# A change to a kernel

A Trainium2 kernel in raw Bass. Each change is traced through the code before it is run; then its result is given, and at the end why.

## The kernel

This version passes the check below. Parts that the changes do not touch are left out, as marked.

~~~python
from contextlib import ExitStack
import concourse.bass as bass
from concourse import mybir
ALU = mybir.AluOpType
ACT = mybir.ActivationFunctionType
F32 = mybir.dt.float32
BF16 = mybir.dt.bfloat16
I32 = mybir.dt.int32
P = 128
D = 128
H = 4
C = D // H
HC = C + 1
GATW = H * HC
BIG = 1.5e38
NEG_SLOPE, GAT_EPS = 0.2, 1e-16
LN_EPS, BN_EPS, STD_EPS, PNA_DELTA = 1e-5, 1e-5, 1e-30, 2.5
MEAN0, GAT, PNA, MEAN1, MEAN2 = "mean0", "gat", "pna", "mean1", "mean2"
KINDS = [MEAN0, GAT, GAT, GAT, PNA, MEAN1, MEAN2]
GAT_FIRST, PNA_PASS, OUT_PASS = 1, 4, 6
NORMED = [0, 1, 4, 5]
SLOTS = 4
ROWS_SLOTS = 2
class Pass:
    def __init__(self, number, kind, lane, before):
        self.number, self.kind = number, kind
        self.steps = 7 if kind == PNA else 14
        self.groups = lane // self.steps
        self.rounds = self.groups // SLOTS
        self.table_w = H * HC + 2 * H if kind == GAT else D
        self.step_w = {PNA: 3 * D, GAT: self.table_w}.get(kind, D)
        self.gather_at = D if kind == PNA else 0
        self.state_w = {PNA: 4 * D, GAT: GATW + H}.get(kind, D)
        self.ops = 1 if kind in (MEAN0, MEAN1, MEAN2) else 2
        self.updates = self.groups * self.steps * self.ops
        b = before
        self.gathers0 = b.gathers0 + b.rounds * b.steps * 16 if b else 0
        self.groups0 = b.groups0 + b.groups if b else 0
        self.steps0 = (b.steps0 + b.updates if b else 0) + 1
        self.rows0 = b.rows0 + b.groups // ROWS_SLOTS * 16 if b else 0
        self.small0 = b.small0 + (12 * b.groups if b.kind == GAT else 0) if b else 0
        self.exps0 = b.exps0 + (b.groups if b.kind == GAT else 0) if b else 0
    def gathered(self, rnd):
        return self.gathers0 + self.steps * 16 + rnd * (self.steps * 16)
    def updated(self, rnd, s):
        n = self.steps * self.ops
        return rnd * (SLOTS * n) + (self.steps0 + (s + 1) * n)
def build(nc, x, src, dst, W0, b0, Ws, Wd, att_s, att_d, gat_b, M_w, M_b, U_w, U_b, gamma, beta,
          W1n, W1r, b1, W2n, W2r, b2, out):
    N, E = x.shape[0], src.shape[0]
    NT = 25
    NP = N // NT
    NN = P * NT
    LANE = 784
    EP = P * LANE
    LAST_LANE = E - (P - 1) * LANE
    HI = NN // P
    assert N == NP * NT and NP <= P and 0 < LAST_LANE <= LANE and LANE % (14 * SLOTS) == 0
    passes = []
    for n, kind in enumerate(KINDS):
        passes.append(Pass(n, kind, LANE, passes[-1] if passes else None))
    GMAX = max(SLOTS * p.steps * p.step_w for p in passes)
    RMAX = max(ROWS_SLOTS * p.steps * p.state_w for p in passes)
    TW = max(p.table_w for p in passes)
    with ExitStack() as ctx:
        def sb(name, shape, dt=F32):
            return ctx.enter_context(nc.sbuf_tensor(name, shape, dt))
        def ps(name, shape):
            return ctx.enter_context(nc.psum_tensor(name, shape, F32))
        def sem(name):
            return ctx.enter_context(nc.semaphore(name))
        table_d = {w: nc.dram_tensor(f"table{w}", (NN, w), F32).ap() for w in {p.table_w for p in passes}}
        rows_d = {w: nc.dram_tensor(f"rows{w}", (EP, w), F32).ap() for w in {p.state_w for p in passes}}
        start_ad_d = nc.dram_tensor("start_ad", (EP + NN, H), F32).ap()
        degree_d = nc.dram_tensor("degree", (NN,), F32).ap()
        start_d = nc.dram_tensor("start", (NN,), F32).ap()
        last_d = nc.dram_tensor("last", (NN,), F32).ap()
        xt = sb("xt", [P, NT, D])
        hT = sb("hT", [P, NT, P])
        root = sb("root", [P, NT, D])
        ring = sb("ring", [P, GMAX + RMAX])
        side = sb("side", [P, max(LANE * H, NT * (GATW + H))])
        pick = sb("pick", [P, NN])
        src_i = sb("src_i", [P, LANE], I32)
        dst_i = sb("dst_i", [P, LANE], I32)
        lo_hi = sb("lo_hi", [P, 2, LANE])
        keep = sb("keep", [P, 2, LANE])
        fresh = sb("fresh", [P, LANE])
        src_win = sb("src_win", [P, SLOTS, 14], I32)
        keep_win = sb("keep_win", [P, SLOTS, 2, 14])
        onehot = sb("onehot", [P, 2, 14, P + HI], BF16)
        iota_lo = sb("iota_lo", [P, P])
        zeros_b = sb("zeros_b", [P, P], BF16)
        ident = sb("ident", [P, P])
        ones = sb("ones", [P, P])
        before = sb("before", [P, P])
        lane_last = sb("lane_last", [P, 2])
        node_id = sb("node_id", [P, NT])
        same = sb("same", [P, 2, P])
        dlast = sb("dlast", [P, 2, P])
        dfirst_i = sb("dfirst_i", [P, 1], I32)
        hist = sb("hist", [HI, P])
        deg = sb("deg", [P, NT])
# ... lines 104 to 106 left out
        has = sb("has", [P, NT])
# ... lines 108 to 110 left out
        amp = sb("amp", [P, NT])
# ... lines 112 to 128 left out
        lane_x = sb("lane_x", [P, 4, P])
        lane_s = sb("lane_s", [P, 4, P])
        lane_e = sb("lane_e", [P, 2, P])
        Z = sb("Z", [P, 4 * D])
        sm = sb("sm", [P, 3, NT, 2 * H])
        rden = sb("rden", [P, NT, H])
        aggT = sb("aggT", [P, 2, 4 * P])
        bn = sb("bn", [P, 3, D])
        psT = [ps(f"psT{i}", [P, 512]) for i in range(2)]
        psY = [ps(f"psY{i}", [P, 512]) for i in range(2)]
        psL = ps("psL", [P, 512])
        psZ = ps("psZ", [P, 512])
        psH = ps("psH", [P, 512])
        psS = ps("psS", [P, 512])
# ... lines 143 to 145 left out
        w_d = flat[:, 16 * D:19 * D].rearrange("p (l d) -> p l d", d=D)
        att_sb = flat[:, 19 * D:25 * D].rearrange("p (a l d) -> p a l d", l=3, d=D)
        part_i = ring[:, 0:LANE].bitcast(I32)
        def gathered_rows(p, s):
            n = p.steps * p.step_w
            return ring[:, s * n:(s + 1) * n].rearrange("p (k w) -> p k w", w=p.step_w)
        def state_rows(p, r):
            n = p.steps * p.state_w
            return ring[:, GMAX + r * n:GMAX + (r + 1) * n].rearrange("p (k w) -> p k w", w=p.state_w)
        def ytab(p):
            return ring[:, 0:NT * p.table_w].rearrange("p (t w) -> p t w", w=p.table_w)
        u = ring[:, NT * TW:NT * (TW + D)].rearrange("p (t w) -> p t w", w=D)
        bc_start = ring[:, 3400:3400 + NN]
        bc_last = ring[:, 3400 + NN:3400 + 2 * NN]
        assert 3400 + 2 * NN <= GMAX
        def ends(p):
            return ring[:, 0:NT * p.state_w].rearrange("p (t w) -> p t w", w=p.state_w)
        def pick_t(t):
            return pick[:].rearrange("q (p t) -> q t p", t=NT)[:, t, :]
        ad_lane = side[:, 0:LANE * H].rearrange("p (j h) -> p j h", h=H)
# ... lines 166 to 168 left out
        src_in, dst_in, x_in = sem("src_in"), sem("dst_in"), sem("x_in")
        w_in = sem("w_in")
        zero_in = sem("zero_in")
        const_rdy = sem("const_rdy")
# ... lines 173 to 181 left out
        y_ps, y_rdy = sem("y_ps"), sem("y_rdy")
        table_out = sem("table_out")
        ad_scattered = sem("ad_scattered")
        ad_in, ad_first_in = sem("ad_in"), sem("ad_first_in")
        gathered = [sem(f"gathered{s}") for s in range(SLOTS)]
        gate = sem("gate")
        src_rdy, keep_rdy = sem("src_rdy"), sem("keep_rdy")
        updated = sem("updated")
        small = sem("small")
        exp_in, exp_rdy = sem("exp_in"), sem("exp_rdy")
        sq_rdy = sem("sq_rdy")
        rows_out = [sem(f"rows_out{r}") for r in range(ROWS_SLOTS)]
        onehot_rdy, counted = sem("onehot_rdy"), sem("counted")
# ... lines 195 to 228 left out
        def _(sp):
# ... lines 230 to 233 left out
            sp.wait_ge(cleared, 2)
            sp.dma_start(src_i[0:P - 1, :], src[0:(P - 1) * LANE].rearrange("(p j) -> p j", j=LANE)).then_inc(src_in, 16)
            sp.dma_start(src_i[P - 1:P, 0:LAST_LANE],
                         src[(P - 1) * LANE:E].rearrange("(a j) -> a j", a=1)).then_inc(src_in, 16)
            sp.wait_ge(cleared, 3)
            sp.dma_start(xt[0:NP, :, :], x.rearrange("(p t) d -> p t d", t=NT)).then_inc(x_in, 16)
            for to, frm in loads:
                sp.dma_start(to, frm).then_inc(w_in, 16)
            sp.wait_ge(cleared, 4)
            sp.dma_start(start_ad_d[0:EP, :].rearrange("(p j) h -> p (j h)", p=P),
                         side[:, 0:LANE * H]).then_inc(zero_in, 16)
            for p in passes:
                sp.wait_ge(y_rdy, 2 * NT * (p.number + 1))
                sp.dma_start(table_d[p.table_w].rearrange("(p t) w -> p t w", t=NT), ytab(p)).then_inc(table_out, 16)
                if p.kind == GAT:
                    sp.wait_ge(ad_scattered, 16 * NT * (p.number - GAT_FIRST + 1))
                    sp.dma_start(ad_lane, start_ad_d[0:EP, :].rearrange("(p j) h -> p j h", p=P)).then_inc(ad_in, 16)
                lanes = rows_d[p.state_w].rearrange("(p j) w -> p j w", j=LANE)
                def store(rnd):
                    for s in range(SLOTS):
                        sp.wait_ge(updated, p.updated(rnd, s))
                        sp.dma_start(lanes[:, bass.ds(rnd * (SLOTS * p.steps) + s * p.steps, p.steps), :],
                                     state_rows(p, s % ROWS_SLOTS)).then_inc(rows_out[s % ROWS_SLOTS], 16)
                with sp.Fori(0, p.rounds, 1) as rnd:
                    store(rnd)
                if p.number == 0:
                    sp.wait_ge(hist_rdy, 1)
                    sp.dma_start(degree_d.rearrange("(a b) -> a b", b=P), hist[:]).then_inc(hist_out, 16)
                    sp.wait_ge(hist_out, 16)
# ... lines 263 to 266 left out
                    sp.wait_ge(seg_out, 32)
                    sp.dma_start(bc_start, start_d.partition_broadcast(P)).then_inc(seg_in, 16)
                    sp.dma_start(bc_last, last_d.partition_broadcast(P)).then_inc(seg_in, 16)
            sp.wait_ge(done, 1)
            sp.dma_start(out.rearrange("(p t) d -> p t d", t=NT), xt[0:NP, :, :]).then_inc(stored, 16)
# ... lines 272 to 277 left out
        def _(pool):
# ... lines 279 to 291 left out
            for p in passes:
                g = p.number - GAT_FIRST
                if p.kind == GAT:
# ... lines 295 to 298 left out
                    for t in range(NT):
                        pool.indirect_dma_start(out=start_ad_d, out_offset=bass.IndirectOffsetOnAxis(
                            ap=start_i[:, t:t + 1], axis=0), in_=ytab(p)[:, t, GATW + H:GATW + 2 * H],
                            in_offset=None).then_inc(ad_scattered, 16)
                pool.wait_ge(table_out, 16 * (p.number + 1))
                table = table_d[p.table_w]
                if p.kind == GAT:
                    pool.indirect_dma_start(out=ad_first[:, 0:p.table_w], out_offset=None, in_=table,
                                            in_offset=bass.IndirectOffsetOnAxis(ap=dfirst_i[:, 0:1], axis=0)
                                            ).then_inc(ad_first_in, 16)
                    pool.wait_ge(ad_scattered, 16 * NT * (g + 1))
                def gather(rnd):
                    for s in range(SLOTS):
                        pool.wait_ge(src_rdy, rnd * SLOTS + (p.groups0 + s + 1))
                        if type(rnd) is not int:
                            pool.sem_inc(gate, 1)
                        if type(rnd) is not int or rnd > 0:
                            pool.wait_ge(updated, p.updated(rnd - 1, s))
                            if type(rnd) is not int:
                                pool.sem_inc(gate, 1)
                        rows = gathered_rows(p, s)
                        for k in range(p.steps):
                            pool.indirect_dma_start(
                                out=rows[:, k, p.gather_at:p.gather_at + p.table_w], out_offset=None, in_=table,
                                in_offset=bass.IndirectOffsetOnAxis(ap=src_win[:, s, k:k + 1], axis=0)
                            ).then_inc(gathered[s], 16)
                gather(0)
                with pool.Fori(1, p.rounds, 1) as rnd:
                    gather(rnd)
                pool.wait_ge(index_rdy, 2)
                for r in range(ROWS_SLOTS):
                    pool.wait_ge(rows_out[r], p.rows0 + p.groups // ROWS_SLOTS * 16)
                pool.wait_ge(laneT_ps, p.number + 1)
                for t in range(NT):
                    pool.indirect_dma_start(out=ends(p)[:, t, :], out_offset=None, in_=rows_d[p.state_w],
# ... lines 334 to 336 left out
        def _(act):
# ... lines 338 to 340 left out
            for p in passes:
                if p.number in NORMED:
                    norm += 1
                    act.wait_ge(var_rdy, norm)
                    nc.scalar.activation(rstd[:], mv[:, :, 1], ACT.Sqrt, bias=eps[:, 0:1]).then_inc(std_rdy, 1)
                for b in range(7):
                    k = min(4, NT - 4 * b)
                    act.wait_ge(hT_ps, 7 * p.number + b + 1)
                    nc.scalar.activation(hT[:, 4 * b:4 * b + k, :],
                                         psT[b % 2][:, 0:k * P].rearrange("f (t n) -> f t n", n=P),
                                         ACT.Relu).then_inc(hT_rdy, 1)
                def window(rnd, s):
                    at = bass.ds(rnd * (SLOTS * p.steps) + s * p.steps, p.steps)
                    z = s % SLOTS
                    nc.scalar.copy(src_win[:, z, 0:p.steps], src_i[:, at]).then_inc(src_rdy, 1)
                    nc.scalar.copy(keep_win[:, z, :, 0:p.steps], keep[:, :, at]).then_inc(keep_rdy, 1)
                def group(rnd, s, final):
                    if not (final and s >= SLOTS - 2):
                        if type(rnd) is not int or rnd > 0 or s >= 2:
                            act.wait_ge(gathered[(s - 2) % SLOTS], p.gathered(rnd if s >= 2 else rnd - 1))
                            act.wait_ge(updated, p.updated(rnd, s - 2))
                        window(rnd, s + 2)
                    if p.kind == GAT:
                        act.wait_ge(small, rnd * (12 * SLOTS) + (p.small0 + 12 * s + 9))
                        nc.scalar.activation(cw_b[:], d_b[:], ACT.Exp).then_inc(exp_rdy, 1)
                    if p.kind == PNA:
                        rows = gathered_rows(p, s)
                        act.wait_ge(gathered[s], p.gathered(rnd))
                        nc.scalar.activation(rows[:, :, 0:D], rows[:, :, D:2 * D], ACT.Square).then_inc(sq_rdy, 1)
                        nc.scalar.mul(rows[:, :, 2 * D:3 * D], rows[:, :, D:2 * D], -1.0).then_inc(sq_rdy, 1)
                if p.number:
                    act.wait_ge(updated, p.steps0 - 1)
                window(0, 0)
                window(0, 1)
                for s in range(SLOTS):
                    group(0, s, False)
                with act.Fori(1, p.rounds - 1, 1) as rnd:
                    for s in range(SLOTS):
# ... lines 379 to 381 left out
                if p.number == 0:
                    act.wait_ge(ln_in, 1)
                    nc.scalar.activation(amp[:], deg[:], ACT.Ln, bias=1.0).then_inc(ln_rdy, 1)
                if p.kind == GAT:
                    g = p.number - GAT_FIRST
# ... lines 387 to 402 left out
        def _(pe):
            pe.wait_ge(const_rdy, 5)
            pe.wait_ge(w_in, 16 * len(loads))
            for b in range(4):
                if b >= 2:
                    pe.wait_ge(wT_rdy, b - 1)
                for k in range(4):
                    ins = nc.tensor.transpose(psT[b % 2][:, k * P:(k + 1) * P], w_raw[:, 4 * b + k, :], ident[:])
                ins.then_inc(wT_ps, 1)
            pe.wait_ge(dl_rdy, 1)
            nc.tensor.transpose(psL[:, 0:P], dlast[:, 0, :], ident[:]).then_inc(dl_ps, 1)
            pe.wait_ge(wT_rdy, 4)
            for p in passes:
                g = p.number - GAT_FIRST
                pe.wait_ge(u_rdy, p.number + 1)
                for b in range(7):
                    if b >= 2:
                        pe.wait_ge(hT_rdy, 7 * p.number + b - 1)
                    for t in range(4 * b, min(4 * b + 4, NT)):
                        ins = nc.tensor.transpose(psT[b % 2][:, (t % 4) * P:(t % 4 + 1) * P], u[:, t, :], ident[:])
# ... lines 423 to 425 left out
                for t in range(NT):
                    pe.wait_ge(hT_rdy, 7 * p.number + t // 4 + 1)
                    if t >= 2:
                        pe.wait_ge(y_rdy, 2 * NT * p.number + 2 * (t - 1))
                    nc.tensor.matmul(psY[t % 2][:, 0:w.shape[1]], hT[:, t, :], w, start=True, stop=True).then_inc(y_ps, 1)
                if p.number == 0:
                    pe.wait_ge(cleared, 5)
                    nc.tensor.matmul(psH[0:HI, 0:P], zeros_b[:, 0:HI], zeros_b[:], start=True, stop=False,
                                     skip_group_check=True)
                    def count(rnd):
                        for s in range(SLOTS):
                            pe.wait_ge(onehot_rdy, rnd * (2 * SLOTS) + 2 * (s + 1))
                            for k in range(p.steps):
                                ins = nc.tensor.matmul(psH[0:HI, 0:P], onehot[:, s % 2, k, P:P + HI],
                                                       onehot[:, s % 2, k, 0:P], start=False, stop=False,
                                                       skip_group_check=True)
                            ins.then_inc(counted, 1)
                    with pe.Fori(0, p.rounds, 1) as rnd:
                        count(rnd)
                    nc.tensor.matmul(psH[0:HI, 0:P], zeros_b[:, 0:HI], zeros_b[:], start=False, stop=True,
                                     skip_group_check=True).then_inc(counted, 1)
                    pe.wait_ge(sums_rdy, 1)
                    nc.tensor.matmul(psS[:, 0:1], before[:], tmp[:, 0, NT - 1:NT], start=True, stop=True).then_inc(base_ps, 1)
                    pe.wait_ge(pick_rdy, 1)
                    for t in range(NT):
                        ins = nc.tensor.matmul(psS[:, 32 + t:33 + t], pick_t(t), ones[:, 0:1], start=True, stop=True)
                    ins.then_inc(cross_ps, 1)
                parts = {GAT: 3, PNA: 4}.get(p.kind, 1)
                if p.kind == GAT:
                    pe.wait_ge(laneL_rdy, 3 * (g + 1))
                else:
                    pe.wait_ge(updated, p.updated(p.rounds - 1, SLOTS - 1))
# ... lines 458 to 503 left out
        def _(dve):
            v = nc.vector
            chain = [0]
            def link(ins):
                chain[0] += 1
                ins.then_inc(dve_chain, 1)
                dve.wait_ge(dve_chain, chain[0])
            def over_heads(a, n):
                return a.unsqueeze(len(a.shape)).broadcast_to(list(a.shape) + [n])
            def over_feats(a):
                return a.unsqueeze(2).broadcast_to([P, NT, D])
            def over_tiles(a):
                return a.unsqueeze(1).broadcast_to([P, NT, D])
# ... lines 517 to 548 left out
                for n in range(3):
                    link(v.reduce_sum(w_att[:, n, D + H * k:D + H * (k + 1)],
                                      att_sb[:, k, n, :].rearrange("p (h c) -> p h c", h=H), mybir.AxisListType.X))
            dve.wait_ge(x_in, 16)
            norm = 0
            for p in passes:
                g = p.number - GAT_FIRST
                if p.number in NORMED:
# ... lines 557 to 569 left out
                y = ytab(p)
                if p.kind == GAT:
                    link(v.memset(y[:, :, C:GATW:HC], 1.0))
                for t in range(NT):
                    dve.wait_ge(y_ps, NT * p.number + t + 1)
                    pt = psY[t % 2]
                    if p.kind == GAT:
                        v.tensor_copy(y[:, t, 0:GATW].rearrange("p (h c) -> p h c", h=H)[:, :, 0:C],
                                      pt[:, 0:D].rearrange("p (h c) -> p h c", h=H)).then_inc(y_rdy, 1)
                        v.tensor_copy(y[:, t, GATW:GATW + 2 * H], pt[:, D:D + 2 * H]).then_inc(y_rdy, 1)
                    elif p.kind == MEAN0:
                        v.tensor_copy(y[:, t, :], pt[:, 0:D]).then_inc(y_rdy, 1)
                        v.tensor_copy(root[:, t, :], pt[:, 0:D]).then_inc(y_rdy, 1)
                    else:
                        bias = {PNA: BM, MEAN1: B1, MEAN2: B2}[p.kind]
                        v.tensor_copy(y[:, t, :], pt[:, 0:D]).then_inc(y_rdy, 1)
                        v.tensor_tensor(root[:, t, :], pt[:, D:2 * D], rowb[:, bias, :], ALU.add).then_inc(y_rdy, 1)
                if p.kind == GAT:
                    dve.wait_ge(ad_in, 16 * (g + 1))
                    link(v.tensor_tensor(ad_lane, ad_lane, over_heads(fresh[:], H), ALU.mult))
                    dve.wait_ge(ad_first_in, 16 * (g + 1))
# ... lines 591 to 595 left out
                if p.number:
                    for r in range(ROWS_SLOTS):
                        dve.wait_ge(rows_out[r], p.rows0)
                dve.wait_ge(table_out, 16 * (p.number + 1))
                v.memset(state_rows(p, 1)[:, p.steps - 1, :], 0.0).then_inc(updated, 1)
                def group(rnd, s):
                    rows, r = gathered_rows(p, s), s % ROWS_SLOTS
                    state = state_rows(p, r)
                    prev = [state_rows(p, 1 - r)[:, p.steps - 1, :]] + [state[:, k, :] for k in range(p.steps - 1)]
                    n0 = p.steps0 + s * p.steps * p.ops
                    at = rnd * (SLOTS * p.steps * p.ops)
                    if p.number == 0:
                        if type(rnd) is not int or rnd > 0 or s >= 2:
                            dve.wait_ge(counted, rnd * SLOTS + (s - 1))
                        for c, (a, n) in enumerate(((0, P), (P, HI))):
                            digit = lo_hi[:, c, bass.ds(rnd * (SLOTS * p.steps) + s * p.steps, p.steps)]
# ... lines 612 to 621 left out
                        def after(n):
                            dve.wait_ge(small, sat + (s0 + n))
# ... lines 624 to 653 left out
                    elif p.kind == PNA:
                        dve.wait_ge(sq_rdy, rnd * (2 * SLOTS) + 2 * (s + 1))
                        for k in range(p.steps):
                            dve.wait_ge(updated, at + (n0 + 2 * k - (1 if s or k or type(rnd) is not int or rnd else 0)))
                            v.scalar_tensor_tensor(state[:, k, 0:2 * D], prev[k][:, 0:2 * D], kw[:, 0, k:k + 1],
                                                   rows[:, k, 0:2 * D], ALU.mult, ALU.add).then_inc(updated, 1)
                            dve.wait_ge(updated, at + (n0 + 2 * k))
                            v.scalar_tensor_tensor(state[:, k, 2 * D:4 * D], prev[k][:, 2 * D:4 * D], kw[:, 1, k:k + 1],
                                                   rows[:, k, D:3 * D], ALU.min, ALU.max).then_inc(updated, 1)
                    else:
                        for k in range(p.steps):
                            dve.wait_ge(updated, at + (n0 + k))
                            v.scalar_tensor_tensor(state[:, k, :], prev[k], kw[:, 0, k:k + 1], rows[:, k, :],
                                                   ALU.mult, ALU.add).then_inc(updated, 1)
                for s in range(SLOTS):
                    group(0, s)
                with dve.Fori(1, p.rounds, 1) as rnd:
                    for s in range(SLOTS):
                        group(rnd, s)
                dve.wait_ge(updated, p.updated(p.rounds - 1, SLOTS - 1))
                if p.number == 0:
                    dve.wait_ge(counted, p.groups + 1)
                    v.tensor_copy(hist[:], psH[0:HI, 0:P]).then_inc(hist_rdy, 1)
                    dve.wait_ge(deg_in, 16)
                    v.tensor_copy(tmp[:, 3, :], deg[:]).then_inc(ln_in, 1)
# ... lines 679 to 681 left out
                    link(v.tensor_scalar(last[:], tmp[:, 0, :], psS[:, 0:1], None, ALU.add))
                    v.tensor_tensor(start[:], last[:], deg[:], ALU.subtract).then_inc(seg_rdy, 1)
                    dve.wait_ge(seg_rdy, 1)
                    v.tensor_scalar(last[:], last[:], -1.0, None, ALU.add).then_inc(seg_rdy, 1)
# ... lines 686 to 696 left out
                    link(v.reciprocal(tmp[:, 2, :], tmp[:, 2, :]))
                    link(v.tensor_tensor(hrec[:], tmp[:, 2, :], has[:], ALU.mult))
                    dve.wait_ge(ln_rdy, 1)
                    link(v.tensor_scalar(att[:], amp[:], 1e-30, None, ALU.add))
                    link(v.reciprocal(att[:], att[:]))
                    link(v.tensor_scalar(att[:], att[:], PNA_DELTA, None, ALU.mult))
                    link(v.tensor_scalar(amp[:], amp[:], 1.0 / PNA_DELTA, None, ALU.mult))
                    dve.wait_ge(seg_in, 32)
                    link(v.tensor_scalar(pick[:], bc_start, lane_last[:, 0:1], None, ALU.is_le))
                    link(v.scalar_tensor_tensor(pick[:], bc_last, lane_last[:, 0:1], pick[:], ALU.is_gt, ALU.mult))
                    v.scalar_tensor_tensor(pick[:], bc_last, lane_last[:, 1:2], pick[:], ALU.is_le, ALU.mult).then_inc(pick_rdy, 1)
                    dve.wait_ge(cross_ps, 1)
                    link(v.tensor_scalar(cbias[:], psS[:, 32:32 + NT], -1.0, BIG, ALU.add, ALU.mult))
# ... lines 710 to 829 left out
_INS = ["x", "src", "dst", "L0_gnn_W", "L0_gnn_b", "L1_gnn_Ws", "L1_gnn_Wd", "L1_gnn_att_s", "L1_gnn_att_d", "L1_gnn_b",
        "L2_gnn_M_w", "L2_gnn_M_b", "L2_gnn_U_w", "L2_gnn_U_b", "L2_gnn_bn_gamma", "L2_gnn_bn_beta",
        "L3_gnn_W1_neigh", "L3_gnn_W1_root", "L3_gnn_b1", "L3_gnn_W2_neigh", "L3_gnn_W2_root", "L3_gnn_b2"]
def kernel(**inputs):
# ... lines 834 to 839 left out
    for name in _INS:
        a = _np.ascontiguousarray(inputs[name])
        arrays[f"in_{name}_dram"] = a
        args.append(nc.dram_tensor(f"in_{name}_dram", a.shape, _mybir.dt.from_np(a.dtype), kind="ExternalInput").ap())
    x = inputs["x"]
    args.append(nc.dram_tensor("out_0_dram", tuple(x.shape), _mybir.dt.float32, kind="ExternalOutput").ap())
# ... lines 846 to 849 left out
~~~

## The check

Each version is built for the chip and then run in the instruction-level simulator with its race detector on. The run must end, and the outputs must be finite and agree with the reference within bounds. A version can fail by a data race, a semaphore race, a deadlock, NaN or inf, wrong values, a read of memory that it has not written, or a refusal by the build. The simulator fills memory that was never written with NaN and refuses most reads of bytes that still belong to an earlier tile. The race detector takes semaphore waits and drains, with what follows from them, as order. Queue order serves between TensorE's matmuls and transposes, except in the row-tile case below; on another engine it does not order a compute instruction's write after an earlier compute instruction's read, whatever the distance. It also counts as data races, when nothing orders them, two engines on one PSUM bank and 32-partition quadrant, reads included; two matmuls from different row tiles of one tiling mode into one bank and quadrant; and two Pool instructions in which different Q7 cores both read or both write the same 16 partitions, the cores being counted from each operand's start partition. A wait on an engine's compute instruction covers its earlier compute instructions. Most reads of SBUF or PSUM bytes last written under another tensor's name are refused, padding included.

## Change 1, to the kernel above

~~~diff
--- before.py
+++ after.py
@@ -5,6 +5,7 @@
 ACT = mybir.ActivationFunctionType
 F32 = mybir.dt.float32
 BF16 = mybir.dt.bfloat16
+F16 = mybir.dt.float16
 I32 = mybir.dt.int32
 P = 128
 D = 128
@@ -25,6 +26,8 @@
     def __init__(self, number, kind, lane, before):
         self.number, self.kind = number, kind
         self.steps = 7 if kind == PNA else 14
+        self.by_pe = self.steps // 7
+        self.by_dma = self.steps - self.by_pe
         self.groups = lane // self.steps
         self.rounds = self.groups // SLOTS
         self.table_w = H * HC + 2 * H if kind == GAT else D
@@ -34,14 +37,15 @@
         self.ops = 1 if kind in (MEAN0, MEAN1, MEAN2) else 2
         self.updates = self.groups * self.steps * self.ops
         b = before
-        self.gathers0 = b.gathers0 + b.rounds * b.steps * 16 if b else 0
+        self.gathers0 = b.gathers0 + b.rounds * b.by_dma * 16 if b else 0
         self.groups0 = b.groups0 + b.groups if b else 0
         self.steps0 = (b.steps0 + b.updates if b else 0) + 1
         self.rows0 = b.rows0 + b.groups // ROWS_SLOTS * 16 if b else 0
+        self.src_bc0 = b.src_bc0 + b.groups // 2 * 16 if b else 0
         self.small0 = b.small0 + (12 * b.groups if b.kind == GAT else 0) if b else 0
         self.exps0 = b.exps0 + (b.groups if b.kind == GAT else 0) if b else 0
     def gathered(self, rnd):
-        return self.gathers0 + self.steps * 16 + rnd * (self.steps * 16)
+        return self.gathers0 + self.by_dma * 16 + rnd * (self.by_dma * 16)
     def updated(self, rnd, s):
         n = self.steps * self.ops
         return rnd * (SLOTS * n) + (self.steps0 + (s + 1) * n)
@@ -51,6 +55,7 @@
     NT = 25
     NP = N // NT
     NN = P * NT
+    MID = N // 2
     LANE = 784
     EP = P * LANE
     LAST_LANE = E - (P - 1) * LANE
@@ -72,6 +77,7 @@
         table_d = {w: nc.dram_tensor(f"table{w}", (NN, w), F32).ap() for w in {p.table_w for p in passes}}
         rows_d = {w: nc.dram_tensor(f"rows{w}", (EP, w), F32).ap() for w in {p.state_w for p in passes}}
         start_ad_d = nc.dram_tensor("start_ad", (EP + NN, H), F32).ap()
+        pe_src_d = nc.dram_tensor("pe_src_d", (2, 2 * LANE // 14 * P), F16).ap()
         degree_d = nc.dram_tensor("degree", (NN,), F32).ap()
         start_d = nc.dram_tensor("start", (NN,), F32).ap()
         last_d = nc.dram_tensor("last", (NN,), F32).ap()
@@ -83,12 +89,10 @@
         pick = sb("pick", [P, NN])
         src_i = sb("src_i", [P, LANE], I32)
         dst_i = sb("dst_i", [P, LANE], I32)
-        lo_hi = sb("lo_hi", [P, 2, LANE])
         keep = sb("keep", [P, 2, LANE])
         fresh = sb("fresh", [P, LANE])
         src_win = sb("src_win", [P, SLOTS, 14], I32)
         keep_win = sb("keep_win", [P, SLOTS, 2, 14])
-        onehot = sb("onehot", [P, 2, 14, P + HI], BF16)
         iota_lo = sb("iota_lo", [P, P])
         zeros_b = sb("zeros_b", [P, P], BF16)
         ident = sb("ident", [P, P])
@@ -97,7 +101,6 @@
         lane_last = sb("lane_last", [P, 2])
         node_id = sb("node_id", [P, NT])
         same = sb("same", [P, 2, P])
-        dlast = sb("dlast", [P, 2, P])
         dfirst_i = sb("dfirst_i", [P, 1], I32)
         hist = sb("hist", [HI, P])
         deg = sb("deg", [P, NT])
@@ -132,8 +135,10 @@
         Z = sb("Z", [P, 4 * D])
         sm = sb("sm", [P, 3, NT, 2 * H])
         rden = sb("rden", [P, NT, H])
-        aggT = sb("aggT", [P, 2, 4 * P])
         bn = sb("bn", [P, 3, D])
+        table_s = sb("table_s", [P, NT, 3, TW], BF16)
+        src_bc = sb("src_bc", [P, 2, 2 * P], F16)
+        node_c = sb("node_c", [P, NT])
         psT = [ps(f"psT{i}", [P, 512]) for i in range(2)]
         psY = [ps(f"psY{i}", [P, 512]) for i in range(2)]
         psL = ps("psL", [P, 512])
@@ -146,6 +151,13 @@
         w_d = flat[:, 16 * D:19 * D].rearrange("p (l d) -> p l d", d=D)
         att_sb = flat[:, 19 * D:25 * D].rearrange("p (a l d) -> p a l d", l=3, d=D)
         part_i = ring[:, 0:LANE].bitcast(I32)
+        lo_hi = pick[:, 0:2 * LANE].rearrange("p (a j) -> p a j", a=2)
+        onehot = side[:].bitcast(BF16)[:, 0:2 * 14 * (P + HI)].rearrange("p (a k w) -> p a k w", a=2, k=14)
+        dlast = lane_s[:, 0:2, :]
+        pe_src = Z[0:2 * LANE // 14, 0:P].bitcast(F16).rearrange("k (v p) -> k v p", p=P)
+        def is_src_of(p):
+            at = side[:, 0:NT * P] if p.kind == PNA else hT[:].rearrange("f t n -> f (t n)")
+            return at.bitcast(BF16).rearrange("p (t e) -> p t e", t=NT)
         def gathered_rows(p, s):
             n = p.steps * p.step_w
             return ring[:, s * n:(s + 1) * n].rearrange("p (k w) -> p k w", w=p.step_w)
@@ -158,6 +170,9 @@
         bc_start = ring[:, 3400:3400 + NN]
         bc_last = ring[:, 3400 + NN:3400 + 2 * NN]
         assert 3400 + 2 * NN <= GMAX
+        aggT = ring[:, NT * 4 * D:NT * 4 * D + 8 * P].rearrange("p (a w) -> p a w", a=2)
+        rest = ring[:, NT * (TW + D):NT * (2 * TW + D)].rearrange("p (t w) -> p t w", w=TW)
+        assert NT * (2 * TW + D) <= GMAX and NT * 4 * D + 8 * P <= GMAX + RMAX
         def ends(p):
             return ring[:, 0:NT * p.state_w].rearrange("p (t w) -> p t w", w=p.state_w)
         def pick_t(t):
@@ -185,6 +200,12 @@
         ad_in, ad_first_in = sem("ad_in"), sem("ad_first_in")
         gathered = [sem(f"gathered{s}") for s in range(SLOTS)]
         gate = sem("gate")
+        pe_src_ps, pe_src_rdy, pe_src_out = sem("pe_src_ps"), sem("pe_src_rdy"), sem("pe_src_out")
+        pe_cols = sem("pe_cols")
+        src_bc_in = [sem(f"src_bc_in{z}") for z in range(2)]
+        is_src_rdy = sem("is_src_rdy")
+        fetched, fetched_rdy = sem("fetched"), sem("fetched_rdy")
+        hi_rdy, rest_rdy, mid_rdy, split_rdy = sem("hi_rdy"), sem("rest_rdy"), sem("mid_rdy"), sem("split_rdy")
         src_rdy, keep_rdy = sem("src_rdy"), sem("keep_rdy")
         updated = sem("updated")
         small = sem("small")
@@ -242,6 +263,9 @@
             sp.wait_ge(cleared, 4)
             sp.dma_start(start_ad_d[0:EP, :].rearrange("(p j) h -> p (j h)", p=P),
                          side[:, 0:LANE * H]).then_inc(zero_in, 16)
+            sp.wait_ge(pe_src_rdy, 2)
+            sp.dma_start(pe_src_d.rearrange("v (k p) -> k v p", p=P), pe_src).then_inc(pe_src_out, 16)
+            sp.wait_ge(pe_src_out, 16)
             for p in passes:
                 sp.wait_ge(y_rdy, 2 * NT * (p.number + 1))
                 sp.dma_start(table_d[p.table_w].rearrange("(p t) w -> p t w", t=NT), ytab(p)).then_inc(table_out, 16)
@@ -249,13 +273,25 @@
                     sp.wait_ge(ad_scattered, 16 * NT * (p.number - GAT_FIRST + 1))
                     sp.dma_start(ad_lane, start_ad_d[0:EP, :].rearrange("(p j) h -> p j h", p=P)).then_inc(ad_in, 16)
                 lanes = rows_d[p.state_w].rearrange("(p j) w -> p j w", j=LANE)
-                def store(rnd):
+                def broadcast(rnd, s):
+                    n = p.by_pe * P
+                    sp.dma_start(src_bc[:, s % 2, 0:n], pe_src_d[1 if p.kind == PNA else 0, bass.ds(
+                        rnd * (SLOTS * n) + s * n, n)].partition_broadcast(P)).then_inc(src_bc_in[s % 2], 16)
+                if p.number:
+                    sp.wait_ge(is_src_rdy, NT * p.groups0)
+                broadcast(0, 0)
+                broadcast(0, 1)
+                def store(rnd, final=False):
                     for s in range(SLOTS):
+                        if not (final and s >= SLOTS - 2):
+                            sp.wait_ge(is_src_rdy, rnd * (NT * SLOTS) + NT * (p.groups0 + s + 1))
+                            broadcast(rnd, s + 2)
                         sp.wait_ge(updated, p.updated(rnd, s))
                         sp.dma_start(lanes[:, bass.ds(rnd * (SLOTS * p.steps) + s * p.steps, p.steps), :],
                                      state_rows(p, s % ROWS_SLOTS)).then_inc(rows_out[s % ROWS_SLOTS], 16)
-                with sp.Fori(0, p.rounds, 1) as rnd:
+                with sp.Fori(0, p.rounds - 1, 1) as rnd:
                     store(rnd)
+                store(p.rounds - 1, final=True)
                 if p.number == 0:
                     sp.wait_ge(hist_rdy, 1)
                     sp.dma_start(degree_d.rearrange("(a b) -> a b", b=P), hist[:]).then_inc(hist_out, 16)
@@ -307,6 +343,7 @@
                                             in_offset=bass.IndirectOffsetOnAxis(ap=dfirst_i[:, 0:1], axis=0)
                                             ).then_inc(ad_first_in, 16)
                     pool.wait_ge(ad_scattered, 16 * NT * (g + 1))
+                pool.wait_ge(split_rdy, 5 * (p.number + 1))
                 def gather(rnd):
                     for s in range(SLOTS):
                         pool.wait_ge(src_rdy, rnd * SLOTS + (p.groups0 + s + 1))
@@ -317,7 +354,7 @@
                             if type(rnd) is not int:
                                 pool.sem_inc(gate, 1)
                         rows = gathered_rows(p, s)
-                        for k in range(p.steps):
+                        for k in range(p.by_dma):
                             pool.indirect_dma_start(
                                 out=rows[:, k, p.gather_at:p.gather_at + p.table_w], out_offset=None, in_=table,
                                 in_offset=bass.IndirectOffsetOnAxis(ap=src_win[:, s, k:k + 1], axis=0)
@@ -349,11 +386,31 @@
                     nc.scalar.activation(hT[:, 4 * b:4 * b + k, :],
                                          psT[b % 2][:, 0:k * P].rearrange("f (t n) -> f t n", n=P),
                                          ACT.Relu).then_inc(hT_rdy, 1)
+                for b in range(6):
+                    w = p.table_w
+                    if b < 5:
+                        act.wait_ge(y_rdy, 2 * NT * p.number + 10 * (b + 1))
+                        nc.scalar.copy(table_s[:, 5 * b:5 * b + 5, 0, 0:w], ytab(p)[:, 5 * b:5 * b + 5, :]).then_inc(hi_rdy, 1)
+                    if b >= 1:
+                        act.wait_ge(rest_rdy, 5 * p.number + b)
+                        nc.scalar.copy(table_s[:, 5 * b - 5:5 * b, 1, 0:w], rest[:, 5 * b - 5:5 * b, 0:w]).then_inc(mid_rdy, 1)
                 def window(rnd, s):
                     at = bass.ds(rnd * (SLOTS * p.steps) + s * p.steps, p.steps)
                     z = s % SLOTS
                     nc.scalar.copy(src_win[:, z, 0:p.steps], src_i[:, at]).then_inc(src_rdy, 1)
                     nc.scalar.copy(keep_win[:, z, :, 0:p.steps], keep[:, :, at]).then_inc(keep_rdy, 1)
+                def fetch(rnd, s, final=False):
+                    if final and s == SLOTS:
+                        return
+                    act.wait_ge(fetched, rnd * SLOTS + (p.groups0 + s + 1))
+                    z = s % SLOTS
+                    if type(rnd) is not int or rnd > 0 or s >= SLOTS:
+                        act.wait_ge(updated, p.updated(rnd - 1, s))
+                    rows = gathered_rows(p, z)
+                    for k in range(p.by_pe):
+                        ins = nc.scalar.copy(rows[:, p.by_dma + k, p.gather_at:p.gather_at + p.table_w],
+                                             psY[k][:, 0:p.table_w])
+                    ins.then_inc(fetched_rdy, 1)
                 def group(rnd, s, final):
                     if not (final and s >= SLOTS - 2):
                         if type(rnd) is not int or rnd > 0 or s >= 2:
@@ -363,15 +420,22 @@
                     if p.kind == GAT:
                         act.wait_ge(small, rnd * (12 * SLOTS) + (p.small0 + 12 * s + 9))
                         nc.scalar.activation(cw_b[:], d_b[:], ACT.Exp).then_inc(exp_rdy, 1)
-                    if p.kind == PNA:
+                        fetch(rnd, s + 1, final)
+                    elif p.kind == PNA:
                         rows = gathered_rows(p, s)
                         act.wait_ge(gathered[s], p.gathered(rnd))
                         nc.scalar.activation(rows[:, :, 0:D], rows[:, :, D:2 * D], ACT.Square).then_inc(sq_rdy, 1)
                         nc.scalar.mul(rows[:, :, 2 * D:3 * D], rows[:, :, D:2 * D], -1.0).then_inc(sq_rdy, 1)
+                        fetch(rnd, s + 1, final)
+                    else:
+                        fetch(rnd, s + 1, final)
                 if p.number:
                     act.wait_ge(updated, p.steps0 - 1)
                 window(0, 0)
                 window(0, 1)
+                act.wait_ge(split_rdy, 5 * (p.number + 1))
+                act.wait_ge(table_out, 16 * (p.number + 1))
+                fetch(0, 0)
                 for s in range(SLOTS):
                     group(0, s, False)
                 with act.Fori(1, p.rounds - 1, 1) as rnd:
@@ -411,6 +475,10 @@
                 ins.then_inc(wT_ps, 1)
             pe.wait_ge(dl_rdy, 1)
             nc.tensor.transpose(psL[:, 0:P], dlast[:, 0, :], ident[:]).then_inc(dl_ps, 1)
+            for c in range(2):
+                pe.wait_ge(pe_cols, c + 1)
+                nc.tensor.transpose(psS[0:2 * LANE // 14, c * P:(c + 1) * P], lane_x[:, c, 0:2 * LANE // 14],
+                                    ident[:]).then_inc(pe_src_ps, 1)
             pe.wait_ge(wT_rdy, 4)
             for p in passes:
                 g = p.number - GAT_FIRST
@@ -428,20 +496,39 @@
                     if t >= 2:
                         pe.wait_ge(y_rdy, 2 * NT * p.number + 2 * (t - 1))
                     nc.tensor.matmul(psY[t % 2][:, 0:w.shape[1]], hT[:, t, :], w, start=True, stop=True).then_inc(y_ps, 1)
+                def fetch(rnd):
+                    for s in range(SLOTS):
+                        for k in range(p.by_pe):
+                            if type(rnd) is not int or rnd > 0 or s > 0:
+                                if k == 0:
+                                    pe.wait_ge(fetched_rdy, rnd * SLOTS + (p.groups0 + s))
+                            for t in range(NT):
+                                if k == 0:
+                                    pe.wait_ge(is_src_rdy, rnd * (NT * SLOTS) + (NT * (p.groups0 + s) + t + 1))
+                                for c in range(3):
+                                    ins = nc.tensor.matmul(psY[k][:, 0:p.table_w], is_src_of(p)[:, t, k * P:(k + 1) * P],
+                                                           table_s[:, t, c, 0:p.table_w],
+                                                           start=(t == 0 and c == 0), stop=(t == NT - 1 and c == 2))
+                        ins.then_inc(fetched, 1)
+                        if p.number == 0:
+                            count(rnd, s)
+                pe.wait_ge(y_rdy, 2 * NT * (p.number + 1))
+                pe.wait_ge(split_rdy, 5 * (p.number + 1))
                 if p.number == 0:
                     pe.wait_ge(cleared, 5)
                     nc.tensor.matmul(psH[0:HI, 0:P], zeros_b[:, 0:HI], zeros_b[:], start=True, stop=False,
                                      skip_group_check=True)
-                    def count(rnd):
-                        for s in range(SLOTS):
-                            pe.wait_ge(onehot_rdy, rnd * (2 * SLOTS) + 2 * (s + 1))
-                            for k in range(p.steps):
-                                ins = nc.tensor.matmul(psH[0:HI, 0:P], onehot[:, s % 2, k, P:P + HI],
-                                                       onehot[:, s % 2, k, 0:P], start=False, stop=False,
-                                                       skip_group_check=True)
-                            ins.then_inc(counted, 1)
-                    with pe.Fori(0, p.rounds, 1) as rnd:
-                        count(rnd)
+                    def count(rnd, s):
+                        pe.wait_ge(onehot_rdy, rnd * (2 * SLOTS) + 2 * (s + 1))
+                        for k in range(p.steps):
+                            ins = nc.tensor.matmul(psH[0:HI, 0:P], onehot[:, s % 2, k, P:P + HI],
+                                                   onehot[:, s % 2, k, 0:P], start=False, stop=False,
+                                                   skip_group_check=True)
+                        ins.then_inc(counted, 1)
+                fetch(0)
+                with pe.Fori(1, p.rounds, 1) as rnd:
+                    fetch(rnd)
+                if p.number == 0:
                     nc.tensor.matmul(psH[0:HI, 0:P], zeros_b[:, 0:HI], zeros_b[:], start=False, stop=True,
                                      skip_group_check=True).then_inc(counted, 1)
                     pe.wait_ge(sums_rdy, 1)
@@ -549,7 +636,19 @@
                 for n in range(3):
                     link(v.reduce_sum(w_att[:, n, D + H * k:D + H * (k + 1)],
                                       att_sb[:, k, n, :].rearrange("p (h c) -> p h c", h=H), mybir.AxisListType.X))
+            dve.wait_ge(src_in, 32)
+            dve.wait_ge(const_rdy, 5)
+            link(v.tensor_scalar(node_c[:], node_id[:], -float(MID), None, ALU.add))
+            for c, n in enumerate((14, 7)):
+                m = n // 7
+                cols = src_i[:].rearrange("p (g n) -> p g n", n=n)[:, :, n - m:n]
+                v.tensor_scalar(lane_x[:, c, 0:2 * LANE // 14].rearrange("p (g m) -> p g m", m=m), cols,
+                                -float(MID), None, ALU.add).then_inc(pe_cols, 1)
+            for c in range(2):
+                dve.wait_ge(pe_src_ps, c + 1)
+                v.tensor_copy(pe_src[:, c, :], psS[0:2 * LANE // 14, c * P:(c + 1) * P]).then_inc(pe_src_rdy, 1)
             dve.wait_ge(x_in, 16)
+            dve.wait_ge(zero_in, 16)
             norm = 0
             for p in passes:
                 g = p.number - GAT_FIRST
@@ -570,6 +669,18 @@
                 y = ytab(p)
                 if p.kind == GAT:
                     link(v.memset(y[:, :, C:GATW:HC], 1.0))
+                w = p.table_w
+                def split(b):
+                    if 1 <= b <= 5:
+                        at = slice(5 * b - 5, 5 * b)
+                        dve.wait_ge(hi_rdy, 5 * p.number + b)
+                        dve.wait_ge(y_rdy, 2 * NT * p.number + 10 * b)
+                        v.tensor_tensor(rest[:, at, 0:w], y[:, at, :], table_s[:, at, 0, 0:w], ALU.subtract).then_inc(rest_rdy, 1)
+                    if b >= 2:
+                        at = slice(5 * b - 10, 5 * b - 5)
+                        dve.wait_ge(mid_rdy, 5 * p.number + b - 1)
+                        v.tensor_tensor(table_s[:, at, 2, 0:w], rest[:, at, 0:w], table_s[:, at, 1, 0:w],
+                                        ALU.subtract).then_inc(split_rdy, 1)
                 for t in range(NT):
                     dve.wait_ge(y_ps, NT * p.number + t + 1)
                     pt = psY[t % 2]
@@ -584,6 +695,10 @@
                         bias = {PNA: BM, MEAN1: B1, MEAN2: B2}[p.kind]
                         v.tensor_copy(y[:, t, :], pt[:, 0:D]).then_inc(y_rdy, 1)
                         v.tensor_tensor(root[:, t, :], pt[:, D:2 * D], rowb[:, bias, :], ALU.add).then_inc(y_rdy, 1)
+                    if t % 5 == 4:
+                        split(t // 5)
+                split(5)
+                split(6)
                 if p.kind == GAT:
                     dve.wait_ge(ad_in, 16 * (g + 1))
                     link(v.tensor_tensor(ad_lane, ad_lane, over_heads(fresh[:], H), ALU.mult))
@@ -598,8 +713,20 @@
                         dve.wait_ge(rows_out[r], p.rows0)
                 dve.wait_ge(table_out, 16 * (p.number + 1))
                 v.memset(state_rows(p, 1)[:, p.steps - 1, :], 0.0).then_inc(updated, 1)
-                def group(rnd, s):
+                def one_hots(rnd, s):
+                    n = p.by_pe * P
+                    if type(rnd) is not int or rnd > 0 or s > 0:
+                        dve.wait_ge(fetched, rnd * SLOTS + (p.groups0 + s))
+                    dve.wait_ge(src_bc_in[s % 2], rnd * 32 + (p.src_bc0 + s // 2 * 16 + 16))
+                    for t in range(NT):
+                        v.tensor_scalar(is_src_of(p)[:, t, 0:n], src_bc[:, s % 2, 0:n], node_c[:, t:t + 1], None,
+                                        ALU.is_equal).then_inc(is_src_rdy, 1)
+                one_hots(0, 0)
+                def group(rnd, s, final=False):
                     rows, r = gathered_rows(p, s), s % ROWS_SLOTS
+                    if not (final and s == SLOTS - 1):
+                        one_hots(rnd, s + 1)
+                    dve.wait_ge(fetched_rdy, rnd * SLOTS + (p.groups0 + s + 1))
                     state = state_rows(p, r)
                     prev = [state_rows(p, 1 - r)[:, p.steps - 1, :]] + [state[:, k, :] for k in range(p.steps - 1)]
                     n0 = p.steps0 + s * p.steps * p.ops
@@ -667,9 +794,11 @@
                                                    ALU.mult, ALU.add).then_inc(updated, 1)
                 for s in range(SLOTS):
                     group(0, s)
-                with dve.Fori(1, p.rounds, 1) as rnd:
+                with dve.Fori(1, p.rounds - 1, 1) as rnd:
                     for s in range(SLOTS):
                         group(rnd, s)
+                for s in range(SLOTS):
+                    group(p.rounds - 1, s, final=True)
                 dve.wait_ge(updated, p.updated(p.rounds - 1, SLOTS - 1))
                 if p.number == 0:
                     dve.wait_ge(counted, p.groups + 1)
@@ -697,6 +826,7 @@
                     link(v.reciprocal(tmp[:, 2, :], tmp[:, 2, :]))
                     link(v.tensor_tensor(hrec[:], tmp[:, 2, :], has[:], ALU.mult))
                     dve.wait_ge(ln_rdy, 1)
+                    link(v.tensor_tensor(amp[:], amp[:], has[:], ALU.mult))
                     link(v.tensor_scalar(att[:], amp[:], 1e-30, None, ALU.add))
                     link(v.reciprocal(att[:], att[:]))
                     link(v.tensor_scalar(att[:], att[:], PNA_DELTA, None, ALU.mult))
~~~

### Trace

1. The diff, hunk by hunk.
 - The class gains `by_pe` (2, or 1 for PNA), `by_dma` (12 or 6) and `src_bc0`. The `gathered` targets scale with `by_dma`.
 - New DRAM `pe_src_d`. New SBUF `table_s`, `src_bc`, `node_c`. `lo_hi`, `onehot`, `dlast` and `aggT` become views of `pick`, `side`, `lane_s` and `ring`. `pe_src` is a view of `Z`, and `rest` a view of `ring`.
 - New semaphores `pe_src_*`, `pe_cols`, `src_bc_in`, `is_src_rdy`, `fetched*`, `hi_rdy`, `rest_rdy`, `mid_rdy`, `split_rdy`.
 - SP stores `pe_src`, broadcasts source ids, and peels its last round.
 - Pool gathers `by_dma` rows after `split_rdy`.
 - ACT copies the high and middle table parts, and copies fetched rows out of `psY`.
 - PE transposes two blocks into `psS`, then runs one-hot matmuls into `psY`, with `count` interleaved in pass 0.
 - DVE makes `node_c`, `lane_x`, `pe_src`, the split and the one-hots, and peels its last round. `amp` is multiplied by `has`.

2. Shapes. TW = 4*33+8 = 140. GMAX = max(4*7*384, 4*14*140) = 10752 and RMAX = 2*7*512 = 7168. The first new assert gives 25*(280+128) = 10200 <= 10752. The second gives 12800+1024 = 13824 <= 17920. `onehot` needs 2*14*153 = 4284 BF16, and `side` holds 3400*2 = 6800. Both asserts and the view fit.

3. Space. Removed bytes per partition: 6272+8568+1024+4096 = 19960. Added: `table_s` 25*3*140*2 = 21000, `src_bc` 1024, `node_c` 100, together 22124. Growth is 2164 bytes. The total cannot be formed, because allocations are left out.

4. Precision. Is F16 exact for the ids? N is at most 3200, so `src - MID` stays within 1600 in magnitude, and padded node ids stay below 2048 at the printed sizes. Integers of that size are exact in F16. Three BF16 parts carry 24 significand bits and PSUM sums in fp32, so a selected row comes back essentially whole. The values hold.

5. The source columns. For c=0, n=14 and m=2, so `cols` is [P,56,2], 112 values. For c=1, n=7 and m=1, so it is [P,112,1], again 112. Group g's columns land at rows 2g and 2g+1 of the transpose, and `broadcast` reads at `rnd*(4*256)+s*256`. The indices agree. F32 data transposes into F32 `psS`, and DVE casts to F16 in SBUF, so the PSUM write dtype is legal.

6. Order around `psS`. DVE runs:
 - `v.tensor_scalar(lane_x[:, 0, ...]).then_inc(pe_cols, 1)`, value 1
 - the same for c=1, value 2
 - `dve.wait_ge(pe_src_ps, 1)`, then `tensor_copy(pe_src[:, 0, :], psS[0:112, 0:128])`
 - `dve.wait_ge(pe_src_ps, 2)`, then the copy of `psS[0:112, 128:256]`.
 PE runs:
 - `wait_ge(pe_cols, 1)`, transpose into `psS[0:112, 0:128]`, `pe_src_ps` = 1
 - `wait_ge(pe_cols, 2)`, transpose into `psS[0:112, 128:256]`, `pe_src_ps` = 2.
 Does anything keep the second transpose apart from the first DVE copy? The copy waits only for `pe_src_ps` >= 1, which the first transpose supplies. The second transpose waits only for `pe_cols` >= 2, which DVE gives before either copy. PE has no wait on `pe_src_rdy` here. The two accesses are unordered in both directions.

7. Is it one bank? `psS` is [P,512] F32, 2048 bytes, exactly one bank, and both accesses start at partition 0 and cover the same quadrants. Disjoint columns do not help: the Trainium skill's PSUM page says a TensorE write and a VectorE read in one bank and quadrant collide whichever bytes they touch. The detector counts this pair. It is a PSUM bank conflict, before the first pass.

8. Could an earlier wait hide it? DVE waits `src_in` and `const_rdy`, PE waits `dl_rdy`. All of these come before both sides, so none orders the pair. Once `pe_src_ps` is 1, the copy and the next transpose are both free to go.

9. Pass 0 liveness. PE does fetch(s) and then `count(0, s)`, which waits for `onehot_rdy` 2(s+1). DVE's group(s) first does one_hots(s+1), waiting for `fetched` s+1, which PE has given; then `fetched_rdy` s+1, given by ACT's `fetch`. ACT issues fetch(0,0) before its groups and fetch(s+1) inside group s. Its wait `updated(rnd - 1, s)` at s=4 equals group 0 of the current round, which DVE can finish. No cycle appears. SP broadcasts s+2 after `is_src_rdy` NT*(s+1), so `src_bc[s % 2]` is read before it is rewritten.

10. The matmul psY reuse. PE waits `y_rdy` 2*NT*(p+1) before the first fetch and `fetched_rdy` before each later one, and ACT copies only after `fetched`. This pair of banks is closed.

11. PNA on ACT. `fetch(rnd, s+1)` writes `rows[:, 6, D:2 * D]` with `nc.scalar.copy`, and the next group's Square reads `rows[:, :, D:2 * D]`. What orders them? ACT waits `gathered[s]`, which covers only Pool's six DMAs, and `updated(rnd, s-2)`, which DVE reaches from earlier fetches. ACT never waits for `fetched_rdy`. The Trainium skill's Vector engine page reports stale same-engine reads on ScalarE too when no semaphore stands between. This is a second unordered read after write, met in pass 4.

12. Ring views. `rest` spans 6700 to 10200, clear of `ytab` (0 to 3500) and `u` (3500 to 6700). Pool's gathers into that region wait for `split_rdy` 5*(p+1), and ACT's first fetch waits for `split_rdy` and `table_out`. `aggT` at 12800 overlaps state rows, but its writers are in left-out lines, so it carries no weight here.

13. Weighing. The earliest fault is step 6: PE's second transpose into `psS` against DVE's copy of the first half. It is unordered on every schedule and sits in the prologue. The PNA read of step 11 is of the same class and comes later. No deadlock or build refusal shows in the printed lines. The forecast is a data race, reported as a PSUM bank conflict on `psS`.

Verdict before the run: it fails with a data race (chance of passing: 4 in 100).

### Result

The version failed with a data race.

~~~text
PsumBankConflict: PSUM bank conflict (core 0): DVE READ(psS) and the earlier PE WRITE(psS) both use PSUM bank 7, partitions 0-31, and nothing orders them: the earlier instruction is PE instruction #19 and engine DVE is only synchronized with PE instructions through #18.
Prior Instruction I-5519 :  PE Matmult wait:S[pe_cols]>=2 out=[dt.float32@psS_set+128:[[512, 112], [1, 128]]] in=[dt.float32@ident_set:[[128, 128], [1, 128]], dt.float32@lane_x_set+128:[[512, 128], [1, 112]]] start_tensor_calc=True stop_tensor_calc=True is_transpose=True tile_size=(128, 128) tile_position=(0, 0)  update:S[pe_src_ps]++1
Current Instruction I-18214 : DVE TensorCopy wait:S[pe_src_ps]>=1 out=[dt.float16@Z_set:[[1024, 112], [1, 128]]] in=[dt.float32@psS_set:[[512, 112], [1, 128]]]  update:S[pe_src_rdy]++1
~~~

## Trying a fix

Steps 6 and 7 found this: PE #19 is the second transpose into `psS`, bank 7, while the DVE copy waits only for `pe_src_ps` 1, hence PE #18. Both copies must wait for 2. Step 11's Square likewise needs `fetched_rdy`, and that wait is added.

~~~diff
--- before.py
+++ after.py
@@ -425,4 +425,5 @@
                         rows = gathered_rows(p, s)
                         act.wait_ge(gathered[s], p.gathered(rnd))
+                        act.wait_ge(fetched_rdy, rnd * SLOTS + (p.groups0 + s + 1))
                         nc.scalar.activation(rows[:, :, 0:D], rows[:, :, D:2 * D], ACT.Square).then_inc(sq_rdy, 1)
                         nc.scalar.mul(rows[:, :, 2 * D:3 * D], rows[:, :, D:2 * D], -1.0).then_inc(sq_rdy, 1)
@@ -646,5 +647,5 @@
                                 -float(MID), None, ALU.add).then_inc(pe_cols, 1)
             for c in range(2):
-                dve.wait_ge(pe_src_ps, c + 1)
+                dve.wait_ge(pe_src_ps, 2)
                 v.tensor_copy(pe_src[:, c, :], psS[0:2 * LANE // 14, c * P:(c + 1) * P]).then_inc(pe_src_rdy, 1)
             dve.wait_ge(x_in, 16)
~~~

PE needs only `pe_cols` for both transposes, so DVE waiting for 2 cannot deadlock and puts both writes before either read. ACT has issued `fetch(rnd, s)` before group `s`, so the count `groups0 + s + 1` is always reached and orders the copy before Square. Neither wait takes space. What remains is the shared views of `pick`, `side`, `lane_s` and `ring`, whose left-out users may hide another race. Chance of passing: 75 in 100.

The patched version passed the check.

The run confirms both waits together. The patch cures the reported fault: the first copy now follows the second transpose. The `fetched_rdy` hunk was not tested alone; the patched version was not run on a chip. A PE wait for `pe_src_rdy` 1 before the second transpose would also serve. "PE needs only `pe_cols`" is too narrow: `pe.wait_ge(dl_rdy, 1)`, among others, comes first. The lines that raise `dl_rdy` are left out, so it is the passing run that shows this wait to end.

## Why change 1 failed

The deciding rule: a TensorE write and a VectorE read in one PSUM bank and 32-partition quadrant need order, whatever their columns. The check states it, as does the Trainium skill's PSUM page. Before the change, `psS` carried no such transposes, and `pe.wait_ge(pick_rdy, 1)` kept its later matmuls behind DVE's read of `psS[:, 0:1]`.

A run on a chip can go wrong: the PSUM page reports `PSUM_COLLISION` with wrong data for overlapping readers.

The trace in hindsight. The forecast was right, and by the reported cause. Steps 6 and 7 decided it: the `pe_src_ps` 1 and `pe_cols` 2 values, then the single bank of `psS`. Step 4 calls the padded ids small "at the printed sizes", but N is not printed; the assert only bounds it by 3200, so that is a guess. Nothing rests on it, because `node_c` is F32 and only the source ids go through F16. Step 12 leaves `aggT` open because its writers are left out. Step 11's second fault is real by the code: before the change, Square's input came from DMAs that `gathered[s]` covers, while the new row 6 comes from an ACT copy that nothing ordered before Square. The patched version adds that wait; whether its lack alone would fail the check was not run. The pass settles the remaining doubts for the simulator only.

To carry over. When two engines use one PSUM bank and quadrant, check that each access by one is ordered, before or after, against every access by the other. A copy that waits only for the write of its own columns is still open to a later write into the same bank.
